# A change to a kernel

A Trainium2 kernel in raw Bass for eight cores. Each change is traced through the code before it is run; then its result is given, and at the end why.

## The inputs

From the reference program:

~~~python
kernel_name = 'mk_conv_preact_d2_conv_nhwc256_b5a441'
_drawn_inputs = setup_inputs
def setup_inputs(seed: int = 0):
    np.random.seed(seed)
    _w = jnp.asarray
    def _rec_inputs():
        import jax
        import jax.numpy as jnp
        _gk = jax.random.key(seed)
        x = -8.268e-05 + 0.9999 * jax.random.normal(jax.random.fold_in(_gk, 1), (16, 112, 112, 256), jnp.float32)
        return x
    x = _rec_inputs()
    def _L0_conv_setup():
        import jax, jax.numpy as jnp
        import numpy as np
        @jax.custom_vjp
        def ste_sign(x):
            return jnp.where(x >= 0, jnp.ones((), x.dtype), -jnp.ones((), x.dtype))
        def _ste_fwd(x):
            return (ste_sign(x), x)
        def _ste_bwd(x, g):
            return (g * (jnp.abs(x) <= 1).astype(g.dtype),)
        ste_sign.defvjp(_ste_fwd, _ste_bwd)
        key = jax.random.key(seed)
        k1, k2 = jax.random.split(key)
        x = jax.random.normal(k1, (16, 112, 112, 256), dtype=jnp.float32)
        kernel = jax.random.normal(k2, (3, 3, 256, 1), dtype=jnp.float32) * 0.1
        return {'x': x, 'kernel': kernel}
    _L0_conv_all = _L0_conv_setup()
    _L0_conv_in = {k: v for k, v in _L0_conv_all.items() if k in ('kernel', )}
    del _L0_conv_all
    def _L1_conv_setup():
        import jax, jax.numpy as jnp
        import numpy as np
        @jax.custom_vjp
        def ste_sign(x):
            return jnp.where(x >= 0, jnp.ones((), x.dtype), -jnp.ones((), x.dtype))
        def _ste_fwd(x):
            return (ste_sign(x), x)
        def _ste_bwd(x, g):
            return (g * (jnp.abs(x) <= 1).astype(g.dtype),)
        ste_sign.defvjp(_ste_fwd, _ste_bwd)
        key = jax.random.key(seed)
        k1, k2 = jax.random.split(key)
        x = jax.random.normal(k1, (16, 112, 112, 256), dtype=jnp.float32)
        kernel = jax.random.normal(k2, (3, 3, 256, 1), dtype=jnp.float32) * 0.1
        return {'x': x, 'kernel': kernel}
    _L1_conv_all = _L1_conv_setup()
    _L1_conv_in = {k: v for k, v in _L1_conv_all.items() if k in ('kernel', )}
    del _L1_conv_all
    return {
        "x": x,
        "L0_conv_kernel": _L0_conv_in["kernel"],
        "L1_conv_kernel": _L1_conv_in["kernel"],
    }
def setup_inputs(seed=0):
    import zlib
    import numpy as np
    out = dict(_drawn_inputs(seed))
    spreads = {}
    factors = {}
    for name, (base, spread) in spreads.items():
        noise = np.random.default_rng([zlib.crc32(name.encode()), seed]).standard_normal(out[name].shape)
        drawn = base * np.exp(spread * noise) if base else spread * noise
        out[name] = jnp.asarray(drawn.astype(out[name].dtype))
    for name, factor in factors.items():
        out[name] = (out[name] * factor).astype(out[name].dtype)
    return out
~~~

## The kernel

This version passes the check below.

~~~python
from contextlib import ExitStack
import numpy as np
import concourse.bass as bass
from concourse import mybir
from concourse.bass_utils import run_bass_kernel_spmd
ALU = mybir.AluOpType
ACT = mybir.ActivationFunctionType
F32 = mybir.dt.float32
BF16 = mybir.dt.bfloat16
FP8 = mybir.dt.float8e4
U32 = mybir.dt.uint32
BYTE = mybir.dt.uint8
NCORES = 8
N, H, W, C = 16, 112, 112, 256
GROUP = 8
CC = C // NCORES
GROUPS = CC // GROUP
ITEMS = GROUPS * N
BLOCK = 4
BLOCKS = ITEMS // BLOCK
LAYERS = 2
TAPS = 3
M = 128
PITCH = H + 1
BAND_ROW = TAPS * PITCH
CHANNEL_BANDS = LAYERS * BAND_ROW
GAP = M - PITCH + 1
FIRST_BANDS = GROUP * CHANNEL_BANDS
OTHERS_AT = FIRST_BANDS + GAP
BANDS = CC * CHANNEL_BANDS + GAP
BAND_W = BANDS + GAP
ROW_W = M + BANDS + M
BAND_ROWS = CC * LAYERS
FIRST_ROWS = GROUP * LAYERS
COPIES = 28
BUFFERS = 7
SLOTS = 4
SLOT_PITCH = 128
MEAN1_AT = W
MEANS0_AT = W + 1
PAIR = 2
AHEAD = 3
HALF = GROUP // 2
SINGLE_BLOCKS = 3
SINGLE = SINGLE_BLOCKS * BLOCK
LEAD = 6
BEFORE_ROWS = 2
BEFORE_BANDS = 4
BEFORE_OTHERS = 8
GAIN_FROM = 3
BY_SCALAR = (1, 3)
COMPARE_LEAD = 3
WARM_UP = (40, 14, 4)
RING = 2
SUMS = 16
PAIRS = SUMS // PAIR
STORE_ITEMS = 2
HALVED = 2
CONSTANTS = 2 + 2 * LAYERS
DMA = 16
def sign_conv_kernel(nc, x, k, out):
    band_rows = nc.dram_tensor("band_rows", [COPIES, ROW_W], BYTE, kind="Internal").ap()
    with ExitStack() as ctx:
        def sb(name, shape, dt):
            return ctx.enter_context(nc.sbuf_tensor(name, shape, dt))
        def sem(name):
            return ctx.enter_context(nc.semaphore(name))
        blocks = sb("blocks", [H, BUFFERS, BLOCK, GROUP, W], F32)
        bands = sb("bands", [H + 1, BAND_W], FP8)
        signs = [sb(f"signs{layer}", [H + layer, RING, GROUP, W + 2], BF16) for layer in range(LAYERS)]
        unread = [sb(f"unread{layer}", [H, RING, GROUP, W], BF16) for layer in range(LAYERS)]
        pair_sums = sb("pair_sums", [H, PAIRS, 1 + PAIR], F32)
        other_totals = sb("other_totals", [H, SUMS], F32)
        means0 = sb("means0", [H, 2, PAIR], F32)
        conv_sums = sb("conv_sums", [H, SUMS], F32)
        compared = sb("compared", [H, GROUP, W], BF16)
        averager = sb("averager", [H, H], F32)
        idle = sb("idle", [H, M], BF16)
        taps = sb("taps", [BAND_ROWS, TAPS, TAPS], F32)
        tap_rows = sb("tap_rows", [BAND_ROWS, BAND_ROW + 1], FP8)
        zeros = sb("zeros", [COPIES, M], FP8)
        tap_sums = sb("tap_sums", [BAND_ROWS, 3, TAPS], F32)
        sum_rows = sb("sum_rows", [BAND_ROWS, BAND_ROW + 1], FP8)
        slots = ctx.enter_context(nc.psum_tensor("slots", [M, SLOTS, GROUP, SLOT_PITCH], F32))
        taps_loaded = sem("taps_loaded")
        idle_set = sem("idle_set")
        zeros_set = sem("zeros_set")
        taps_signed = sem("taps_signed")
        taps_placed = sem("taps_placed")
        tap_sums_ready = sem("tap_sums_ready")
        sum_rows_ready = sem("sum_rows_ready")
        first_rows_stored = sem("first_rows_stored")
        other_rows_stored = sem("other_rows_stored")
        first_bands = sem("first_bands")
        other_bands = sem("other_bands")
        sums_row = sem("sums_row")
        constants_set = sem("constants_set")
        first_loaded = [sem(f"first_loaded{i}") for i in range(SINGLE)]
        loaded = [sem(f"loaded{b}") for b in range(BUFFERS)]
        stored = [sem(f"stored{b}") for b in range(BUFFERS)]
        image_sum_ready = sem("image_sum_ready")
        conv_sum_ready = sem("conv_sum_ready")
        own_mean0_ready = sem("own_mean0_ready")
        means_ready = sem("means_ready")
        means0_taken = sem("means0_taken")
        sign_ready = [sem("sign0_ready"), sem("sign1_ready")]
        conv_ready = [sem("conv0_ready"), sem("conv1_ready")]
        added = sem("added")
        totals_ready = sem("totals_ready")
        compared_ready = sem("compared_ready")
        def item(i):
            b, j = divmod(i, BLOCK)
            return blocks[:, b % BUFFERS, j, :, :]
        def slot(i):
            return slots[0:H, i % SLOTS, :, 0:W]
        def carried(i):
            return (i + AHEAD) // PAIR if (i + AHEAD) % PAIR == 0 and i + AHEAD < ITEMS else None
        def taken(i):
            return i // PAIR - SLOTS // PAIR + 1
        def mean1_of(i):
            return slots[0:H, i % SLOTS, 0, MEAN1_AT:MEAN1_AT + 1]
        def carried_means0(i):
            return slots[0:H, i % SLOTS, 0, MEANS0_AT:MEANS0_AT + PAIR]
        def mean1_and_carried(i):
            return slots[0:H, i % SLOTS, 0, MEAN1_AT:MEANS0_AT + PAIR]
        def own_mean0(i):
            return slots[0:H, i % SLOTS, 0, MEANS0_AT:MEANS0_AT + 1]
        def mean0_of(i):
            return means0[:, i // PAIR % 2, i % PAIR:i % PAIR + 1]
        def by_scalar(i):
            return SINGLE <= i < ITEMS and i % BLOCK in BY_SCALAR
        def image_sum(i):
            return pair_sums[:, i // PAIR % PAIRS, 1 + i % PAIR:2 + i % PAIR]
        def conv_sum(i):
            return conv_sums[:, i % SUMS:i % SUMS + 1]
        def total_of(i):
            if carried(i) is not None:
                return pair_sums[:, carried(i) % PAIRS, 0:1]
            return other_totals[:, i % SUMS:i % SUMS + 1]
        def total_and_carried(i):
            return pair_sums[:, carried(i) % PAIRS, :]
        def sign_of(layer, i):
            return signs[layer][0:H, i % RING, :, 1:W + 1]
        def valid(i):
            return 0 <= i < ITEMS
        def store_items(b):
            return STORE_ITEMS if b + 1 < BLOCKS else 1
        def parts(i):
            return [slice(0, GROUP)] if i < ITEMS - HALVED else [slice(0, HALF), slice(HALF, GROUP)]
        def parts_before(i):
            return i + max(0, i - (ITEMS - HALVED))
        def store_rows(queue, first, end, at, signal):
            queue.dma_start(
                band_rows[:, M + at:M + at + (end - first) * BAND_ROW].rearrange("r (c t) -> c r t", c=end - first),
                tap_rows[first:end, 0:BAND_ROW].bitcast(BYTE).unsqueeze(1).broadcast_to([end - first, COPIES, BAND_ROW])
            ).then_inc(signal, DMA)
        def store_zeros(queue, at, count, signal):
            queue.dma_start(band_rows[:, at:at + count], zeros[:, 0:count].bitcast(BYTE)).then_inc(signal, DMA)
        def load_bands(queue, first, end, signal):
            for h in range(0, H, COPIES):
                src = bass.AP(band_rows.tensor, M + 1 - h + first, [[ROW_W - 1, COPIES], [1, end - first]])
                queue.dma_start(bands[h:h + COPIES, first:end].bitcast(BYTE), src).then_inc(signal, DMA)
        block = ctx.enter_context(nc.Block())
        @block.sync
        def _(sp):
            def load(b):
                if b >= BUFFERS:
                    sp.wait_ge(stored[b % BUFFERS], b // BUFFERS * (BLOCK // STORE_ITEMS) * DMA)
                sp.dma_start(blocks[:, b % BUFFERS, :, :, :], x[b]).then_inc(loaded[b % BUFFERS], DMA)
            def load_first(i):
                sp.dma_start(item(i), x[i // BLOCK, :, i % BLOCK, :, :]).then_inc(first_loaded[i], DMA)
            def store(i, items, channels):
                b, j = divmod(i, BLOCK)
                sp.dma_start(out[b, :, j:j + items, channels, :], blocks[:, b % BUFFERS, j:j + items, channels, :]
                             ).then_inc(stored[b % BUFFERS], DMA)
            def load_sums(first, end, at):
                end_at = at + (end - first) * BAND_ROW
                sp.dma_start(bands[H:H + 1, at:end_at].bitcast(BYTE).rearrange("p (c t) -> p c t", c=end - first),
                             sum_rows[first:end, 0:BAND_ROW].bitcast(BYTE)).then_inc(sums_row, DMA)
                sp.dma_start(bands[H:H + 1, end_at:end_at + GAP].bitcast(BYTE), zeros[0:1, 0:GAP].bitcast(BYTE)
                             ).then_inc(sums_row, DMA)
            for i in range(BEFORE_ROWS):
                load_first(i)
            sp.wait_ge(first_rows_stored, 3 * DMA)
            for i in range(BEFORE_ROWS, BEFORE_BANDS):
                load_first(i)
            sp.wait_ge(sum_rows_ready, 3)
            load_sums(0, FIRST_ROWS, 0)
            load_sums(FIRST_ROWS, BAND_ROWS, OTHERS_AT)
            sp.wait_ge(first_bands, H // COPIES * DMA)
            for i in range(BEFORE_BANDS, BEFORE_OTHERS):
                load_first(i)
            store_zeros(sp, ROW_W - M, M, other_rows_stored)
            store_rows(sp, FIRST_ROWS, BAND_ROWS, OTHERS_AT, other_rows_stored)
            for i in range(BEFORE_OTHERS, SINGLE):
                load_first(i)
            sp.wait_ge(other_rows_stored, 2 * DMA)
            load_bands(sp, OTHERS_AT, BAND_W, other_bands)
            for b in range(SINGLE_BLOCKS, BUFFERS):
                load(b)
            for b in range(BLOCKS):
                count = store_items(b)
                for i in range(b * BLOCK, (b + 1) * BLOCK, count):
                    for part, channels in enumerate(parts(i)):
                        sp.wait_ge(added, parts_before(i) + count + part)
                        store(i, count, channels)
                if b >= 1 and b - 1 + BUFFERS < BLOCKS:
                    load(b - 1 + BUFFERS)
            for b in range(BUFFERS):
                sp.wait_ge(stored[b], sum(len(parts(i)) for c in range(b, BLOCKS, BUFFERS)
                                          for i in range(c * BLOCK, (c + 1) * BLOCK, store_items(c))) * DMA)
        @block.gpsimd
        def _(pool):
            nc.gpsimd.memset(signs[1][96:H + 1, :, :, :], 1.0).then_inc(constants_set, 1)
            fills = [(signs[layer][0:H, :, :, edge:edge + 1], beside)
                     for layer, beside in enumerate((0.0, 0.5)) for edge in (0, W + 1)]
            fills += [(averager[:, :], 1.0 / (H * W * GROUP))]
            for count, (where, value) in enumerate(fills):
                pool.wait_ge(constants_set, count + 1)
                nc.gpsimd.memset(where, value).then_inc(constants_set, 1)
            for i in range(ITEMS):
                pool.wait_ge(conv_sum_ready, i + 1)
                if i >= SUMS:
                    pool.wait_ge(means_ready, i - SUMS + 1)
                nc.gpsimd.tensor_tensor(total_of(i), image_sum(i), conv_sum(i), ALU.subtract).then_inc(totals_ready, 1)
        @block.scalar
        def _(act):
            def sum_image(i):
                b, j = divmod(i, BLOCK)
                if i < SINGLE:
                    act.wait_ge(first_loaded[i], DMA)
                elif j == 0:
                    whole = sum(c % BUFFERS == b % BUFFERS for c in range(SINGLE_BLOCKS, b + 1))
                    act.wait_ge(loaded[b % BUFFERS], whole * DMA)
                if i >= SUMS:
                    act.wait_ge(means_ready, i - SUMS + 1)
                if i >= RING:
                    act.wait_ge(image_sum_ready, i - RING + 1)
                nc.scalar.activation(unread[0][:, i % RING, :, :], item(i), ACT.Copy,
                                     accum_out=image_sum(i)).then_inc(image_sum_ready, 1)
            def sum_conv(i):
                act.wait_ge(conv_ready[0], i + 1)
                if i >= SUMS:
                    act.wait_ge(means_ready, i - SUMS + 1)
                if i >= RING:
                    act.wait_ge(conv_sum_ready, i - RING + 1)
                nc.scalar.activation(unread[1][:, i % RING, :, :], slot(i), ACT.Copy,
                                     accum_out=conv_sum(i)).then_inc(conv_sum_ready, 1)
            def take_means(i):
                act.wait_ge(means_ready, i + 1)
                nc.scalar.copy(means0[:, carried(i) % 2, :], carried_means0(i)).then_inc(means0_taken, 1)
            def compare(i):
                act.wait_ge(means0_taken, taken(i))
                if any(map(by_scalar, range(i))):
                    act.wait_ge(sign_ready[0], max(filter(by_scalar, range(i))) + 1)
                nc.scalar.activation(compared[:, :, :], item(i), ACT.Sign, bias=mean0_of(i), scale=-1.0
                                     ).then_inc(compared_ready, 1)
            act.dma_start(taps[:, :, :], k.rearrange("c l a b -> (c l) a b")).then_inc(taps_loaded, DMA)
            act.wait_ge(zeros_set, 2)
            store_zeros(act, 0, M, first_rows_stored)
            store_zeros(act, M + FIRST_BANDS, GAP, first_rows_stored)
            act.wait_ge(taps_placed, TAPS)
            store_rows(act, 0, FIRST_ROWS, 0, first_rows_stored)
            sum_image(0)
            act.wait_ge(first_rows_stored, 3 * DMA)
            load_bands(act, 0, OTHERS_AT - 1, first_bands)
            summed = SLOTS
            for i in range(1, summed):
                sum_image(i)
            for i in range(ITEMS):
                if i >= 1 and carried(i - 1) is not None:
                    take_means(i - 1)
                sum_conv(i)
                end = min(summed + (1 if i < GAIN_FROM else 2), i + 1 + LEAD, ITEMS)
                for j in range(summed, end):
                    sum_image(j)
                summed = end
                if by_scalar(i + COMPARE_LEAD):
                    compare(i + COMPARE_LEAD)
        @block.vector
        def _(dve):
            nc.vector.memset(idle[:, :].bitcast(U32), 0).then_inc(idle_set, 1)
            nc.vector.memset(tap_rows[:, :].bitcast(U32), 0).then_inc(zeros_set, 1)
            nc.vector.memset(zeros[:, :].bitcast(U32), 0).then_inc(zeros_set, 1)
            dve.wait_ge(taps_loaded, DMA)
            nc.vector.tensor_scalar(taps[:, :, :], taps[:, :, :], 0.0, 0.5,
                                    ALU.is_ge, ALU.subtract).then_inc(taps_signed, 1)
            dve.wait_ge(taps_signed, 1)
            dve.wait_ge(zeros_set, 2)
            row = tap_rows[:, 0:BAND_ROW].rearrange("c (d t) -> c d t", d=TAPS)
            for dy in range(TAPS):
                nc.vector.tensor_scalar(row[:, :, TAPS - 1 - dy], taps[:, dy, :],
                                        -4.0, None, ALU.mult, saturate=False).then_inc(taps_placed, 1)
            upper, lower, whole = (tap_sums[:, s, :] for s in range(3))
            nc.vector.tensor_tensor(upper, taps[:, 0, :], taps[:, 1, :], ALU.add).then_inc(tap_sums_ready, 1)
            nc.vector.tensor_tensor(lower, taps[:, 1, :], taps[:, 2, :], ALU.add).then_inc(tap_sums_ready, 1)
            dve.wait_ge(tap_sums_ready, 2)
            nc.vector.tensor_tensor(whole, upper, taps[:, 2, :], ALU.add).then_inc(tap_sums_ready, 1)
            dve.wait_ge(tap_sums_ready, 3)
            sums = sum_rows[:, 0:BAND_ROW].rearrange("c (d t) -> c d t", d=TAPS)
            nc.vector.tensor_scalar(sums, whole.unsqueeze(2).broadcast_to([BAND_ROWS, TAPS, PITCH]),
                                    2.0, None, ALU.mult, saturate=False).then_inc(sum_rows_ready, 1)
            dve.wait_ge(sum_rows_ready, 1)
            nc.vector.tensor_scalar(sums[:, :, 0], lower, 2.0, None, ALU.mult,
                                    saturate=False).then_inc(sum_rows_ready, 1)
            nc.vector.tensor_scalar(sums[:, :, H - 1], upper, 2.0, None, ALU.mult,
                                    saturate=False).then_inc(sum_rows_ready, 1)
            dve.wait_ge(constants_set, CONSTANTS)
            def sign0(i):
                if i < SLOTS:
                    dve.wait_ge(own_mean0_ready, i + 1)
                else:
                    dve.wait_ge(means0_taken, taken(i))
                if i >= RING:
                    dve.wait_ge(conv_ready[0], i - RING + 1)
                if by_scalar(i):
                    dve.wait_ge(compared_ready, sum(map(by_scalar, range(i + 1))))
                    nc.vector.tensor_scalar(sign_of(0, i), compared[:, :, :], 0.0, 0.5,
                                            ALU.is_le, ALU.subtract).then_inc(sign_ready[0], 1)
                else:
                    mean = own_mean0(i) if i < SLOTS else mean0_of(i)
                    nc.vector.tensor_scalar(sign_of(0, i), item(i), mean, 0.5,
                                            ALU.is_ge, ALU.subtract).then_inc(sign_ready[0], 1)
            def bit1(i):
                dve.wait_ge(means_ready, i + 1)
                if i >= RING:
                    dve.wait_ge(conv_ready[1], i - RING + 1)
                nc.vector.scalar_tensor_tensor(sign_of(1, i), slot(i), mean1_of(i), item(i),
                                               ALU.add, ALU.is_le).then_inc(sign_ready[1], 1)
            def add(i):
                for part, channels in enumerate(parts(i)):
                    dve.wait_ge(conv_ready[1], parts_before(i) + 1 + part)
                    nc.vector.tensor_tensor(item(i)[:, channels, :], item(i)[:, channels, :], slot(i)[:, channels, :],
                                            ALU.subtract).then_inc(added, 1)
            for t in range(-1, ITEMS + 3):
                if valid(t + 1):
                    sign0(t + 1)
                if valid(t - 2):
                    bit1(t - 2)
                if valid(t - 3):
                    add(t - 3)
        @block.tensor
        def _(pe):
            def warm_up(count):
                for _ in range(count):
                    nc.tensor.matmul(slots[:, SLOTS - 1, 0, :], idle[:, :], idle[:, :], start=True, stop=True,
                                     skip_group_check=True)
            def bring_own_mean0(i):
                pe.wait_ge(image_sum_ready, i + 1)
                nc.tensor.matmul(own_mean0(i), averager[:, :], image_sum(i),
                                 start=True, stop=True, skip_group_check=True).then_inc(own_mean0_ready, 1)
            def means(i):
                pe.wait_ge(totals_ready, i + 1)
                if carried(i) is None:
                    where, what = mean1_of(i), total_of(i)
                else:
                    pe.wait_ge(image_sum_ready, (carried(i) + 1) * PAIR)
                    where, what = mean1_and_carried(i), total_and_carried(i)
                nc.tensor.matmul(where, averager[:, :], what,
                                 start=False, stop=True, skip_group_check=True).then_inc(means_ready, 1)
            def take_slot(i):
                if i >= SLOTS:
                    pe.wait_ge(added, i - SLOTS + 1)
            def conv(layer, i):
                g = i // N
                if i == 0:
                    pe.wait_ge(first_bands, H // COPIES * DMA)
                    if layer == 1:
                        pe.wait_ge(sums_row, 4 * DMA)
                elif i == N:
                    pe.wait_ge(other_bands, H // COPIES * DMA)
                pe.wait_ge(sign_ready[layer], i + 1)
                for c in range(GROUP):
                    for dx in range(TAPS):
                        at = (((g * GROUP + c) * LAYERS + layer) * TAPS + dx) * PITCH + (GAP if g else 0)
                        last = nc.tensor.matmul(
                            slots[:, i % SLOTS, c, 0:W], bands[0:H + layer, at:at + M],
                            signs[layer][:, i % RING, c, dx:dx + W],
                            start=(layer == 0 and c % HALF == 0 and dx == 0), stop=(layer == 1 and dx == TAPS - 1),
                            skip_group_check=True)
                    if layer == 1 and any(c + 1 == channels.stop for channels in parts(i)):
                        last.then_inc(conv_ready[1], 1)
                if layer == 0:
                    last.then_inc(conv_ready[0], 1)
            pe.wait_ge(idle_set, 1)
            warm_up(WARM_UP[0])
            pe.wait_ge(constants_set, CONSTANTS)
            for i in range(len(WARM_UP) - 1):
                bring_own_mean0(i)
                warm_up(WARM_UP[i + 1])
            for t in range(ITEMS + 3):
                if valid(t - 3):
                    conv(1, t - 3)
                if valid(t):
                    take_slot(t)
                    conv(0, t)
                if t + 2 < SLOTS:
                    bring_own_mean0(t + 2)
                if valid(t - 1):
                    means(t - 1)
def build_program():
    nc = bass.Bass("TRN2", target_bir_lowering=False)
    x = nc.dram_tensor("x", [BLOCKS, H, BLOCK, GROUP, W], F32, kind="ExternalInput").ap()
    k = nc.dram_tensor("k", [CC, LAYERS, TAPS, TAPS], F32, kind="ExternalInput").ap()
    out = nc.dram_tensor("out", [BLOCKS, H, BLOCK, GROUP, W], F32, kind="ExternalOutput").ap()
    sign_conv_kernel(nc, x, k, out)
    return nc
def kernel(x, L0_conv_kernel, L1_conv_kernel):
    x = np.asarray(x).reshape(N // BLOCK, BLOCK, H, W, NCORES, GROUPS, GROUP).transpose(4, 5, 0, 2, 1, 6, 3)
    x = np.ascontiguousarray(x).reshape(NCORES, BLOCKS, H, BLOCK, GROUP, W)
    k = np.stack([np.asarray(a).reshape(TAPS, TAPS, C).transpose(2, 0, 1)
                  for a in (L0_conv_kernel, L1_conv_kernel)], axis=1)
    in_maps = [{"x": x[c], "k": np.ascontiguousarray(k[c * CC:(c + 1) * CC])} for c in range(NCORES)]
    res = run_bass_kernel_spmd(build_program(), in_maps, core_ids=list(range(NCORES)))
    out = np.stack([res.results[c]["out"] for c in range(NCORES)])
    out = out.reshape(NCORES, GROUPS, N // BLOCK, H, BLOCK, GROUP, W).transpose(2, 4, 3, 6, 0, 1, 5)
    return np.ascontiguousarray(out).reshape(N, H, W, C)
~~~

## The check

Each version is built for the chip and then run in the instruction-level simulator with its race detector on. The run must end, and the outputs must be finite and agree with the reference within bounds. A version can fail by a data race, a semaphore race, a deadlock, NaN or inf, wrong values, a read of memory that it has not written, or a refusal by the build. The simulator fills memory that was never written with NaN and refuses most reads of bytes that still belong to an earlier tile.

## Change 1, to the kernel above

~~~diff
--- before.py
+++ after.py
@@ -34,29 +34,27 @@
 FIRST_ROWS = GROUP * LAYERS
 COPIES = 28
 BUFFERS = 7
-SLOTS = 4
-SLOT_PITCH = 128
-MEAN1_AT = W
-MEANS0_AT = W + 1
 PAIR = 2
-AHEAD = 3
-HALF = GROUP // 2
+PAIRS = ITEMS // PAIR
+BLOCK_PAIRS = BLOCK // PAIR
+SLOTS = 2
+SLOT_PITCH = 256
+MEAN1_AT = PAIR * W
+MEANS0_AT = MEAN1_AT + PAIR
+HALVES = 2
+HALF = GROUP // HALVES
+BANK_CHANNELS = 512 // SLOT_PITCH
 SINGLE_BLOCKS = 3
 SINGLE = SINGLE_BLOCKS * BLOCK
-LEAD = 6
+LEAD = 4
 BEFORE_ROWS = 2
 BEFORE_BANDS = 4
 BEFORE_OTHERS = 8
-GAIN_FROM = 3
-BY_SCALAR = (1, 3)
-COMPARE_LEAD = 3
 WARM_UP = (40, 14, 4)
 RING = 2
-SUMS = 16
-PAIRS = SUMS // PAIR
-STORE_ITEMS = 2
-HALVED = 2
-CONSTANTS = 2 + 2 * LAYERS
+SUMS = 8
+HALVED = 1
+CONSTANTS = 7
 DMA = 16
 def sign_conv_kernel(nc, x, k, out):
     band_rows = nc.dram_tensor("band_rows", [COPIES, ROW_W], BYTE, kind="Internal").ap()
@@ -67,12 +65,11 @@
             return ctx.enter_context(nc.semaphore(name))
         blocks = sb("blocks", [H, BUFFERS, BLOCK, GROUP, W], F32)
         bands = sb("bands", [H + 1, BAND_W], FP8)
-        signs = [sb(f"signs{layer}", [H + layer, RING, GROUP, W + 2], BF16) for layer in range(LAYERS)]
+        signs = [sb(f"signs{layer}", [H + 1, RING, GROUP, PAIR, W + 2], BF16) for layer in range(LAYERS)]
         unread = [sb(f"unread{layer}", [H, RING, GROUP, W], BF16) for layer in range(LAYERS)]
-        pair_sums = sb("pair_sums", [H, PAIRS, 1 + PAIR], F32)
-        other_totals = sb("other_totals", [H, SUMS], F32)
-        means0 = sb("means0", [H, 2, PAIR], F32)
-        conv_sums = sb("conv_sums", [H, SUMS], F32)
+        pair_sums = sb("pair_sums", [H, SUMS, 2 * PAIR], F32)
+        means0 = sb("means0", [H, SLOTS, PAIR], F32)
+        conv_sums = sb("conv_sums", [H, SUMS, PAIR], F32)
         compared = sb("compared", [H, GROUP, W], BF16)
         averager = sb("averager", [H, H], F32)
         idle = sb("idle", [H, M], BF16)
@@ -93,7 +90,8 @@
         other_rows_stored = sem("other_rows_stored")
         first_bands = sem("first_bands")
         other_bands = sem("other_bands")
-        sums_row = sem("sums_row")
+        first_sums = sem("first_sums")
+        other_sums = sem("other_sums")
         constants_set = sem("constants_set")
         first_loaded = [sem(f"first_loaded{i}") for i in range(SINGLE)]
         loaded = [sem(f"loaded{b}") for b in range(BUFFERS)]
@@ -101,54 +99,50 @@
         image_sum_ready = sem("image_sum_ready")
         conv_sum_ready = sem("conv_sum_ready")
         own_mean0_ready = sem("own_mean0_ready")
+        totals_ready = sem("totals_ready")
         means_ready = sem("means_ready")
         means0_taken = sem("means0_taken")
-        sign_ready = [sem("sign0_ready"), sem("sign1_ready")]
-        conv_ready = [sem("conv0_ready"), sem("conv1_ready")]
+        compared_ready = sem("compared_ready")
+        sign0_ready = sem("sign0_ready")
+        conv0_ready = sem("conv0_ready")
+        sign1_ready = sem("sign1_ready")
+        conv1_ready = sem("conv1_ready")
         added = sem("added")
-        totals_ready = sem("totals_ready")
-        compared_ready = sem("compared_ready")
+        def pair(p):
+            b, q = divmod(p, BLOCK_PAIRS)
+            return blocks[:, b % BUFFERS, q * PAIR:(q + 1) * PAIR, :, :]
         def item(i):
-            b, j = divmod(i, BLOCK)
-            return blocks[:, b % BUFFERS, j, :, :]
-        def slot(i):
-            return slots[0:H, i % SLOTS, :, 0:W]
-        def carried(i):
-            return (i + AHEAD) // PAIR if (i + AHEAD) % PAIR == 0 and i + AHEAD < ITEMS else None
-        def taken(i):
-            return i // PAIR - SLOTS // PAIR + 1
+            return pair(i // PAIR)[:, i % PAIR, :, :]
+        def channels_of(half):
+            return slice(half * HALF, (half + 1) * HALF)
+        def slot_of(i):
+            j = i % PAIR
+            return slots[0:H, i // PAIR % SLOTS, :, j * W:(j + 1) * W]
+        def means1_and_carried(p):
+            return slots[0:H, p % SLOTS, 0, MEAN1_AT:MEANS0_AT + PAIR]
+        def means1(p):
+            return slots[0:H, p % SLOTS, 0, MEAN1_AT:MEANS0_AT]
         def mean1_of(i):
-            return slots[0:H, i % SLOTS, 0, MEAN1_AT:MEAN1_AT + 1]
-        def carried_means0(i):
-            return slots[0:H, i % SLOTS, 0, MEANS0_AT:MEANS0_AT + PAIR]
-        def mean1_and_carried(i):
-            return slots[0:H, i % SLOTS, 0, MEAN1_AT:MEANS0_AT + PAIR]
-        def own_mean0(i):
-            return slots[0:H, i % SLOTS, 0, MEANS0_AT:MEANS0_AT + 1]
+            at = MEAN1_AT + i % PAIR
+            return slots[0:H, i // PAIR % SLOTS, 0, at:at + 1]
+        def carried_means0(p):
+            return slots[0:H, p % SLOTS, 0, MEANS0_AT:MEANS0_AT + PAIR]
         def mean0_of(i):
-            return means0[:, i // PAIR % 2, i % PAIR:i % PAIR + 1]
+            if i < SLOTS * PAIR:
+                return slots[0:H, i // PAIR, i % PAIR * BANK_CHANNELS, MEANS0_AT:MEANS0_AT + 1]
+            return means0[:, i // PAIR % SLOTS, i % PAIR:i % PAIR + 1]
+        def image_sums(p):
+            return pair_sums[:, (p - SLOTS) % SUMS, PAIR:2 * PAIR]
+        def image_sum(i):
+            return image_sums(i // PAIR)[:, i % PAIR:i % PAIR + 1]
         def by_scalar(i):
-            return SINGLE <= i < ITEMS and i % BLOCK in BY_SCALAR
-        def image_sum(i):
-            return pair_sums[:, i // PAIR % PAIRS, 1 + i % PAIR:2 + i % PAIR]
-        def conv_sum(i):
-            return conv_sums[:, i % SUMS:i % SUMS + 1]
-        def total_of(i):
-            if carried(i) is not None:
-                return pair_sums[:, carried(i) % PAIRS, 0:1]
-            return other_totals[:, i % SUMS:i % SUMS + 1]
-        def total_and_carried(i):
-            return pair_sums[:, carried(i) % PAIRS, :]
-        def sign_of(layer, i):
-            return signs[layer][0:H, i % RING, :, 1:W + 1]
-        def valid(i):
-            return 0 <= i < ITEMS
-        def store_items(b):
-            return STORE_ITEMS if b + 1 < BLOCKS else 1
-        def parts(i):
-            return [slice(0, GROUP)] if i < ITEMS - HALVED else [slice(0, HALF), slice(HALF, GROUP)]
-        def parts_before(i):
-            return i + max(0, i - (ITEMS - HALVED))
+            return SLOTS * PAIR <= i < ITEMS and i % PAIR == 1
+        def scalar_signs(i):
+            return sum(map(by_scalar, range(i)))
+        def sign_of(layer, i, channels):
+            return signs[layer][0:H, i // PAIR % RING, channels, i % PAIR, 1:W + 1]
+        def halved(p):
+            return p >= PAIRS - HALVED
         def store_rows(queue, first, end, at, signal):
             queue.dma_start(
                 band_rows[:, M + at:M + at + (end - first) * BAND_ROW].rearrange("r (c t) -> c r t", c=end - first),
@@ -160,36 +154,34 @@
             for h in range(0, H, COPIES):
                 src = bass.AP(band_rows.tensor, M + 1 - h + first, [[ROW_W - 1, COPIES], [1, end - first]])
                 queue.dma_start(bands[h:h + COPIES, first:end].bitcast(BYTE), src).then_inc(signal, DMA)
+        def load_sums(queue, first, end, at, signal):
+            end_at = at + (end - first) * BAND_ROW
+            queue.dma_start(bands[H:H + 1, at:end_at].bitcast(BYTE).rearrange("p (c t) -> p c t", c=end - first),
+                            sum_rows[first:end, 0:BAND_ROW].bitcast(BYTE)).then_inc(signal, DMA)
+            queue.dma_start(bands[H:H + 1, end_at:end_at + GAP].bitcast(BYTE), zeros[0:1, 0:GAP].bitcast(BYTE)
+                            ).then_inc(signal, DMA)
         block = ctx.enter_context(nc.Block())
         @block.sync
         def _(sp):
             def load(b):
                 if b >= BUFFERS:
-                    sp.wait_ge(stored[b % BUFFERS], b // BUFFERS * (BLOCK // STORE_ITEMS) * DMA)
+                    sp.wait_ge(stored[b % BUFFERS], b // BUFFERS * BLOCK_PAIRS * DMA)
                 sp.dma_start(blocks[:, b % BUFFERS, :, :, :], x[b]).then_inc(loaded[b % BUFFERS], DMA)
             def load_first(i):
                 sp.dma_start(item(i), x[i // BLOCK, :, i % BLOCK, :, :]).then_inc(first_loaded[i], DMA)
-            def store(i, items, channels):
-                b, j = divmod(i, BLOCK)
-                sp.dma_start(out[b, :, j:j + items, channels, :], blocks[:, b % BUFFERS, j:j + items, channels, :]
+            def store(p, channels):
+                b, q = divmod(p, BLOCK_PAIRS)
+                sp.dma_start(out[b, :, q * PAIR:(q + 1) * PAIR, channels, :], pair(p)[:, :, channels, :]
                              ).then_inc(stored[b % BUFFERS], DMA)
-            def load_sums(first, end, at):
-                end_at = at + (end - first) * BAND_ROW
-                sp.dma_start(bands[H:H + 1, at:end_at].bitcast(BYTE).rearrange("p (c t) -> p c t", c=end - first),
-                             sum_rows[first:end, 0:BAND_ROW].bitcast(BYTE)).then_inc(sums_row, DMA)
-                sp.dma_start(bands[H:H + 1, end_at:end_at + GAP].bitcast(BYTE), zeros[0:1, 0:GAP].bitcast(BYTE)
-                             ).then_inc(sums_row, DMA)
             for i in range(BEFORE_ROWS):
                 load_first(i)
             sp.wait_ge(first_rows_stored, 3 * DMA)
             for i in range(BEFORE_ROWS, BEFORE_BANDS):
                 load_first(i)
-            sp.wait_ge(sum_rows_ready, 3)
-            load_sums(0, FIRST_ROWS, 0)
-            load_sums(FIRST_ROWS, BAND_ROWS, OTHERS_AT)
             sp.wait_ge(first_bands, H // COPIES * DMA)
             for i in range(BEFORE_BANDS, BEFORE_OTHERS):
                 load_first(i)
+            load_sums(sp, FIRST_ROWS, BAND_ROWS, OTHERS_AT, other_sums)
             store_zeros(sp, ROW_W - M, M, other_rows_stored)
             store_rows(sp, FIRST_ROWS, BAND_ROWS, OTHERS_AT, other_rows_stored)
             for i in range(BEFORE_OTHERS, SINGLE):
@@ -198,31 +190,35 @@
             load_bands(sp, OTHERS_AT, BAND_W, other_bands)
             for b in range(SINGLE_BLOCKS, BUFFERS):
                 load(b)
-            for b in range(BLOCKS):
-                count = store_items(b)
-                for i in range(b * BLOCK, (b + 1) * BLOCK, count):
-                    for part, channels in enumerate(parts(i)):
-                        sp.wait_ge(added, parts_before(i) + count + part)
-                        store(i, count, channels)
-                if b >= 1 and b - 1 + BUFFERS < BLOCKS:
+            for p in range(PAIRS):
+                if halved(p):
+                    for half in range(HALVES):
+                        sp.wait_ge(added, HALVES * p + half + 1)
+                        store(p, channels_of(half))
+                else:
+                    sp.wait_ge(added, HALVES * (p + 1))
+                    store(p, slice(0, GROUP))
+                b, q = divmod(p, BLOCK_PAIRS)
+                if q == BLOCK_PAIRS - 1 and b >= 1 and b - 1 + BUFFERS < BLOCKS:
                     load(b - 1 + BUFFERS)
             for b in range(BUFFERS):
-                sp.wait_ge(stored[b], sum(len(parts(i)) for c in range(b, BLOCKS, BUFFERS)
-                                          for i in range(c * BLOCK, (c + 1) * BLOCK, store_items(c))) * DMA)
+                sp.wait_ge(stored[b], sum(HALVES if halved(p) else 1 for p in range(PAIRS)
+                                          if p // BLOCK_PAIRS % BUFFERS == b) * DMA)
         @block.gpsimd
         def _(pool):
-            nc.gpsimd.memset(signs[1][96:H + 1, :, :, :], 1.0).then_inc(constants_set, 1)
-            fills = [(signs[layer][0:H, :, :, edge:edge + 1], beside)
-                     for layer, beside in enumerate((0.0, 0.5)) for edge in (0, W + 1)]
-            fills += [(averager[:, :], 1.0 / (H * W * GROUP))]
-            for count, (where, value) in enumerate(fills):
-                pool.wait_ge(constants_set, count + 1)
-                nc.gpsimd.memset(where, value).then_inc(constants_set, 1)
-            for i in range(ITEMS):
-                pool.wait_ge(conv_sum_ready, i + 1)
-                if i >= SUMS:
-                    pool.wait_ge(means_ready, i - SUMS + 1)
-                nc.gpsimd.tensor_tensor(total_of(i), image_sum(i), conv_sum(i), ALU.subtract).then_inc(totals_ready, 1)
+            nc.gpsimd.memset(signs[0][96:H + 1, :, :, :, :], -1.0).then_inc(constants_set, 1)
+            nc.gpsimd.memset(signs[1][96:H + 1, :, :, :, :], 1.0).then_inc(constants_set, 1)
+            pool.wait_ge(constants_set, 2)
+            for layer, beside in enumerate((-0.5, 0.5)):
+                for edge in (0, W + 1):
+                    nc.gpsimd.memset(signs[layer][0:H, :, :, :, edge:edge + 1], beside).then_inc(constants_set, 1)
+            nc.gpsimd.memset(averager[:, :], 1.0 / (H * W * GROUP)).then_inc(constants_set, 1)
+            for p in range(PAIRS):
+                pool.wait_ge(conv_sum_ready, PAIR * (p + 1))
+                if p >= SUMS:
+                    pool.wait_ge(means_ready, p - SUMS + 1)
+                nc.gpsimd.tensor_tensor(pair_sums[:, p % SUMS, 0:PAIR], image_sums(p), conv_sums[:, p % SUMS, :],
+                                        ALU.subtract).then_inc(totals_ready, 1)
         @block.scalar
         def _(act):
             def sum_image(i):
@@ -232,27 +228,28 @@
                 elif j == 0:
                     whole = sum(c % BUFFERS == b % BUFFERS for c in range(SINGLE_BLOCKS, b + 1))
                     act.wait_ge(loaded[b % BUFFERS], whole * DMA)
-                if i >= SUMS:
-                    act.wait_ge(means_ready, i - SUMS + 1)
+                if i // PAIR >= SUMS:
+                    act.wait_ge(totals_ready, i // PAIR - SUMS + 1)
                 if i >= RING:
                     act.wait_ge(image_sum_ready, i - RING + 1)
                 nc.scalar.activation(unread[0][:, i % RING, :, :], item(i), ACT.Copy,
                                      accum_out=image_sum(i)).then_inc(image_sum_ready, 1)
             def sum_conv(i):
-                act.wait_ge(conv_ready[0], i + 1)
-                if i >= SUMS:
-                    act.wait_ge(means_ready, i - SUMS + 1)
+                p = i // PAIR
+                act.wait_ge(conv0_ready, p + 1)
+                if p >= SUMS:
+                    act.wait_ge(totals_ready, p - SUMS + 1)
                 if i >= RING:
                     act.wait_ge(conv_sum_ready, i - RING + 1)
-                nc.scalar.activation(unread[1][:, i % RING, :, :], slot(i), ACT.Copy,
-                                     accum_out=conv_sum(i)).then_inc(conv_sum_ready, 1)
-            def take_means(i):
-                act.wait_ge(means_ready, i + 1)
-                nc.scalar.copy(means0[:, carried(i) % 2, :], carried_means0(i)).then_inc(means0_taken, 1)
+                nc.scalar.activation(unread[1][:, i % RING, :, :], slot_of(i), ACT.Copy,
+                                     accum_out=conv_sums[:, p % SUMS, i % PAIR:i % PAIR + 1]).then_inc(conv_sum_ready, 1)
+            def take_means0(p):
+                act.wait_ge(means_ready, p + 1)
+                nc.scalar.copy(means0[:, p % SLOTS, :], carried_means0(p)).then_inc(means0_taken, 1)
             def compare(i):
-                act.wait_ge(means0_taken, taken(i))
-                if any(map(by_scalar, range(i))):
-                    act.wait_ge(sign_ready[0], max(filter(by_scalar, range(i))) + 1)
+                act.wait_ge(means0_taken, i // PAIR - SLOTS + 1)
+                if scalar_signs(i):
+                    act.wait_ge(sign0_ready, max(filter(by_scalar, range(i))) + 1)
                 nc.scalar.activation(compared[:, :, :], item(i), ACT.Sign, bias=mean0_of(i), scale=-1.0
                                      ).then_inc(compared_ready, 1)
             act.dma_start(taps[:, :, :], k.rearrange("c l a b -> (c l) a b")).then_inc(taps_loaded, DMA)
@@ -264,19 +261,23 @@
             sum_image(0)
             act.wait_ge(first_rows_stored, 3 * DMA)
             load_bands(act, 0, OTHERS_AT - 1, first_bands)
-            summed = SLOTS
+            act.wait_ge(sum_rows_ready, 3)
+            load_sums(act, 0, FIRST_ROWS, 0, first_sums)
+            summed = SLOTS * PAIR
             for i in range(1, summed):
                 sum_image(i)
-            for i in range(ITEMS):
-                if i >= 1 and carried(i - 1) is not None:
-                    take_means(i - 1)
-                sum_conv(i)
-                end = min(summed + (1 if i < GAIN_FROM else 2), i + 1 + LEAD, ITEMS)
-                for j in range(summed, end):
-                    sum_image(j)
+            for p in range(PAIRS):
+                for j in range(PAIR):
+                    sum_conv(p * PAIR + j)
+                end = min(summed + 2 * PAIR, (p + 1 + LEAD) * PAIR, ITEMS)
+                for i in range(summed, end):
+                    sum_image(i)
                 summed = end
-                if by_scalar(i + COMPARE_LEAD):
-                    compare(i + COMPARE_LEAD)
+                if p + SLOTS < PAIRS:
+                    take_means0(p)
+                    for i in range((p + SLOTS) * PAIR, (p + SLOTS + 1) * PAIR):
+                        if by_scalar(i):
+                            compare(i)
         @block.vector
         def _(dve):
             nc.vector.memset(idle[:, :].bitcast(U32), 0).then_inc(idle_set, 1)
@@ -307,97 +308,108 @@
                                     saturate=False).then_inc(sum_rows_ready, 1)
             dve.wait_ge(constants_set, CONSTANTS)
             def sign0(i):
-                if i < SLOTS:
-                    dve.wait_ge(own_mean0_ready, i + 1)
+                p = i // PAIR
+                if p >= RING:
+                    dve.wait_ge(conv0_ready, p - RING + 1)
+                if by_scalar(i):
+                    dve.wait_ge(compared_ready, scalar_signs(i + 1))
+                    nc.vector.tensor_scalar(sign_of(0, i, slice(0, GROUP)), compared[:, :, :], 0.0, 1.0,
+                                            ALU.is_le, ALU.subtract).then_inc(sign0_ready, 1)
                 else:
-                    dve.wait_ge(means0_taken, taken(i))
-                if i >= RING:
-                    dve.wait_ge(conv_ready[0], i - RING + 1)
-                if by_scalar(i):
-                    dve.wait_ge(compared_ready, sum(map(by_scalar, range(i + 1))))
-                    nc.vector.tensor_scalar(sign_of(0, i), compared[:, :, :], 0.0, 0.5,
-                                            ALU.is_le, ALU.subtract).then_inc(sign_ready[0], 1)
-                else:
-                    mean = own_mean0(i) if i < SLOTS else mean0_of(i)
-                    nc.vector.tensor_scalar(sign_of(0, i), item(i), mean, 0.5,
-                                            ALU.is_ge, ALU.subtract).then_inc(sign_ready[0], 1)
-            def bit1(i):
-                dve.wait_ge(means_ready, i + 1)
-                if i >= RING:
-                    dve.wait_ge(conv_ready[1], i - RING + 1)
-                nc.vector.scalar_tensor_tensor(sign_of(1, i), slot(i), mean1_of(i), item(i),
-                                               ALU.add, ALU.is_le).then_inc(sign_ready[1], 1)
-            def add(i):
-                for part, channels in enumerate(parts(i)):
-                    dve.wait_ge(conv_ready[1], parts_before(i) + 1 + part)
-                    nc.vector.tensor_tensor(item(i)[:, channels, :], item(i)[:, channels, :], slot(i)[:, channels, :],
-                                            ALU.subtract).then_inc(added, 1)
-            for t in range(-1, ITEMS + 3):
-                if valid(t + 1):
-                    sign0(t + 1)
-                if valid(t - 2):
-                    bit1(t - 2)
-                if valid(t - 3):
-                    add(t - 3)
+                    if p < SLOTS:
+                        dve.wait_ge(own_mean0_ready, i + 1)
+                    else:
+                        dve.wait_ge(means0_taken, p - SLOTS + 1)
+                    nc.vector.tensor_scalar(sign_of(0, i, slice(0, GROUP)), item(i), mean0_of(i), 1.0,
+                                            ALU.is_ge, ALU.subtract).then_inc(sign0_ready, 1)
+            def bit1(p, half):
+                dve.wait_ge(means_ready, p + 1)
+                if p >= RING:
+                    dve.wait_ge(conv1_ready, HALVES * (p - RING + 1))
+                channels = channels_of(half)
+                for i in range(p * PAIR, (p + 1) * PAIR):
+                    nc.vector.scalar_tensor_tensor(sign_of(1, i, channels), slot_of(i)[:, channels, :], mean1_of(i),
+                                                   item(i)[:, channels, :], ALU.add, ALU.is_le).then_inc(sign1_ready, 1)
+            def add(p, half):
+                dve.wait_ge(conv1_ready, HALVES * p + half + 1)
+                channels = channels_of(half)
+                where = pair(p)[:, :, channels, :]
+                taken = slots[0:H, p % SLOTS, channels, 0:PAIR * W].rearrange("h c (j w) -> h j c w", j=PAIR)
+                nc.vector.tensor_tensor(where, where, taken, ALU.subtract).then_inc(added, 1)
+            for i in range(SLOTS * PAIR):
+                sign0(i)
+            for p in range(PAIRS):
+                for half in range(HALVES):
+                    bit1(p, half)
+                if p + SLOTS < PAIRS:
+                    for i in range((p + SLOTS) * PAIR, (p + SLOTS + 1) * PAIR):
+                        sign0(i)
+                for half in range(HALVES):
+                    add(p, half)
         @block.tensor
         def _(pe):
             def warm_up(count):
                 for _ in range(count):
-                    nc.tensor.matmul(slots[:, SLOTS - 1, 0, :], idle[:, :], idle[:, :], start=True, stop=True,
+                    nc.tensor.matmul(slots[:, SLOTS - 1, GROUP - 1, 0:M], idle[:, :], idle[:, :], start=True, stop=True,
                                      skip_group_check=True)
             def bring_own_mean0(i):
                 pe.wait_ge(image_sum_ready, i + 1)
-                nc.tensor.matmul(own_mean0(i), averager[:, :], image_sum(i),
+                nc.tensor.matmul(mean0_of(i), averager[:, :], image_sum(i),
                                  start=True, stop=True, skip_group_check=True).then_inc(own_mean0_ready, 1)
-            def means(i):
-                pe.wait_ge(totals_ready, i + 1)
-                if carried(i) is None:
-                    where, what = mean1_of(i), total_of(i)
+            def means(p):
+                pe.wait_ge(totals_ready, p + 1)
+                if p + SLOTS < PAIRS:
+                    pe.wait_ge(image_sum_ready, (p + SLOTS + 1) * PAIR)
+                    where, what = means1_and_carried(p), pair_sums[:, p % SUMS, :]
                 else:
-                    pe.wait_ge(image_sum_ready, (carried(i) + 1) * PAIR)
-                    where, what = mean1_and_carried(i), total_and_carried(i)
+                    where, what = means1(p), pair_sums[:, p % SUMS, 0:PAIR]
                 nc.tensor.matmul(where, averager[:, :], what,
                                  start=False, stop=True, skip_group_check=True).then_inc(means_ready, 1)
-            def take_slot(i):
-                if i >= SLOTS:
-                    pe.wait_ge(added, i - SLOTS + 1)
-            def conv(layer, i):
-                g = i // N
-                if i == 0:
-                    pe.wait_ge(first_bands, H // COPIES * DMA)
+            def conv(layer, p):
+                g = p * PAIR // N
+                if layer == 0:
+                    if p == 0:
+                        pe.wait_ge(first_bands, H // COPIES * DMA)
+                        pe.wait_ge(first_sums, 2 * DMA)
+                    elif p * PAIR == N:
+                        pe.wait_ge(other_bands, H // COPIES * DMA)
+                        pe.wait_ge(other_sums, 2 * DMA)
+                    pe.wait_ge(sign0_ready, (p + 1) * PAIR)
+                for half in range(HALVES):
                     if layer == 1:
-                        pe.wait_ge(sums_row, 4 * DMA)
-                elif i == N:
-                    pe.wait_ge(other_bands, H // COPIES * DMA)
-                pe.wait_ge(sign_ready[layer], i + 1)
-                for c in range(GROUP):
-                    for dx in range(TAPS):
-                        at = (((g * GROUP + c) * LAYERS + layer) * TAPS + dx) * PITCH + (GAP if g else 0)
-                        last = nc.tensor.matmul(
-                            slots[:, i % SLOTS, c, 0:W], bands[0:H + layer, at:at + M],
-                            signs[layer][:, i % RING, c, dx:dx + W],
-                            start=(layer == 0 and c % HALF == 0 and dx == 0), stop=(layer == 1 and dx == TAPS - 1),
-                            skip_group_check=True)
-                    if layer == 1 and any(c + 1 == channels.stop for channels in parts(i)):
-                        last.then_inc(conv_ready[1], 1)
+                        pe.wait_ge(sign1_ready, (HALVES * p + half + 1) * PAIR)
+                    elif p >= SLOTS:
+                        pe.wait_ge(added, HALVES * (p - SLOTS) + half + 1)
+                    for c in range(half * HALF, (half + 1) * HALF):
+                        for dx in range(TAPS):
+                            at = (((g * GROUP + c) * LAYERS + layer) * TAPS + dx) * PITCH + (GAP if g else 0)
+                            last = nc.tensor.matmul(
+                                slots[:, p % SLOTS, c, 0:PAIR * W], bands[:, at:at + M],
+                                signs[layer][:, p % RING, c, :, dx:dx + W],
+                                start=(layer == 0 and c % BANK_CHANNELS == 0 and dx == 0),
+                                stop=(layer == 1 and dx == TAPS - 1), skip_group_check=True)
+                    if layer == 1:
+                        last.then_inc(conv1_ready, 1)
                 if layer == 0:
-                    last.then_inc(conv_ready[0], 1)
+                    last.then_inc(conv0_ready, 1)
             pe.wait_ge(idle_set, 1)
             warm_up(WARM_UP[0])
             pe.wait_ge(constants_set, CONSTANTS)
-            for i in range(len(WARM_UP) - 1):
-                bring_own_mean0(i)
-                warm_up(WARM_UP[i + 1])
-            for t in range(ITEMS + 3):
-                if valid(t - 3):
-                    conv(1, t - 3)
-                if valid(t):
-                    take_slot(t)
-                    conv(0, t)
-                if t + 2 < SLOTS:
-                    bring_own_mean0(t + 2)
-                if valid(t - 1):
-                    means(t - 1)
+            bring_own_mean0(0)
+            warm_up(WARM_UP[1])
+            bring_own_mean0(1)
+            warm_up(WARM_UP[2])
+            conv(0, 0)
+            bring_own_mean0(2)
+            bring_own_mean0(3)
+            conv(0, 1)
+            means(0)
+            for p in range(PAIRS):
+                conv(1, p)
+                if p + 1 < PAIRS:
+                    means(p + 1)
+                if p + SLOTS < PAIRS:
+                    conv(0, p + SLOTS)
 def build_program():
     nc = bass.Bass("TRN2", target_bir_lowering=False)
     x = nc.dram_tensor("x", [BLOCKS, H, BLOCK, GROUP, W], F32, kind="ExternalInput").ap()
~~~

### Trace

1. Hunks in order.
 - Constants: SLOTS 4 to 2, SLOT_PITCH 128 to 256, means at columns 224 to 227, SUMS 8, CONSTANTS 7.
 - Buffers: `signs` gains a PAIR dimension and now has row H for both layers; `pair_sums` and `conv_sums` are reshaped.
 - Semaphores: `sums_row` splits into `first_sums` and `other_sums`; sign and conv semaphores are renamed.
 - Helpers index by pair, and `load_sums` takes a queue.
 - sync: `sp.wait_ge(sum_rows_ready, 3)` and both old loads go; one `load_sums(sp, FIRST_ROWS, ...)` appears after the `first_bands` wait. Stores go by pair.
 - gpsimd: fills are regrouped and totals go by pair.
 - scalar: gains the `sum_rows_ready` wait and the first `load_sums`; `take_means0` follows the image sums.
 - vector: bits and adds go by half. tensor: convolutions cover two images, with per-half waits.

2. Space. `signs` grows from 7296 to 14592 bytes per partition; `blocks` takes 100352 and `bands` 21728, so the total stays far below the limit. `slots` is 2*8*256*4 = 16384 bytes, exactly all 8 banks. A bank holds 2 channels. One matmul writes 224 fp32 columns, at 0 to 223 or 256 to 479 of its bank, so it stays inside.

3. Does the layer 0 arithmetic survive? Signs become `is_ge` minus 1.0, which is s/2 - 1/2, with s = ±1. Bands hold -4t. The product is -2ts + 2t. Row H holds -1.0 against 2*whole, giving -2 times the sum of t. These cancel to -2ts, as before. The edge value -0.5 is s = 0, and also cancels. Layer 1 keeps bits 0/1, edge 0.5 and row 1.0. The values agree.

4. Constants count: 2 memsets, then 4 edges, then the averager = 7. The edges wait for 2, and both of the first increments are needed for that. Edge columns 0 and 113 are disjoint. Row 112 keeps -1.0 because later writes cover `0:H`. This closes.

5. Accumulation bits. `start` falls on channels 0, 2, 4, 6, one per bank, at dx = 0. Own means sit at column 226 of channel 0 or 2: banks 0 and 1 for pair 0, banks 4 and 5 for pair 1. conv(0,0) waits for `sign0_ready` 2, so DVE has read both means before the bits are cleared. means(0) then finds columns 224 to 227 clear and overwrites. Warm-up uses bank 7, which conv(0,1) clears later.

6. Sums ring. image_sums(2) lies in entry 0, columns 2:4, beside total(0). means(0) waits for `image_sum_ready` 6. ACT sums 4 items first, then sum_conv(0) and (1) after `conv0_ready` 1, then items 4 to 7, so 6 is reached. Pair 8 writes entry 6 after totals_ready 1; its earlier holder, pair 0, was read by total(0). Pair 10 writes entry 0 after totals_ready 3; conv(0,2) precedes that total and sits behind means(0) on PE, so that read is done. Last trip: means(31) uses only `0:PAIR`. No cycle appears.

7. Who orders `sum_rows` before its readers? DVE writes it with three `tensor_scalar` instructions, each `.then_inc(sum_rows_ready, 1)`. Reader one is on ACT: `act.wait_ge(sum_rows_ready, 3)`, then the first load. That reader is covered.

8. Reader two is on SP: `load_sums(sp, FIRST_ROWS, BAND_ROWS, OTHERS_AT, other_sums)`, reading `sum_rows[16:64]`. SP's waits before it are `first_rows_stored` 48 and `first_bands` 64. `first_rows_stored` comes from ACT DMAs behind `zeros_set` 2 and `taps_placed` 3. DVE increments `taps_placed` before the tap sums and before any write of `sum_rows`. `first_bands` comes from `load_bands(act, ...)`, issued before ACT reaches its `sum_rows_ready` wait. So no path leads from the three DVE writes to SP's DMA. In time the DVE work probably finishes long before the DMA round trips, but nothing orders the pair. This is a race between the DVE writes and a DMA read.

9. `tap_rows` and `zeros`, which SP also reads, are covered through `taps_placed` and `zeros_set` by way of `first_rows_stored`. PE waits for `other_sums` 32 at pair 8, which covers the destination but not the source.

10. Bank sharing. bit1(p, 1) reads `mean1_of(i)`, column 224 or 225 of channel 0, in the slot's first bank. conv(1, p) half 0 waits only for `sign1_ready` (2p+1)*2; for p = 0 that is 2, met by bit1(0, 0). Its matmuls write channels 0 and 1 in that same bank while DVE may be reading the mean for half 1. The columns differ, but the Trainium skill's PSUM page says two engines on one bank and quadrant collide whatever the columns. Nothing orders them.

11. take_means0(p) is a second such access. ACT reads columns 226 and 227 of that bank after `means_ready` p+1 only. bit1(p, 0) waits for the same value, and conv(1, p) does not wait for `means0_taken`. In the old code sign0(i+3), ahead of bit1(i) on DVE, waited for that copy. Now the wait follows both halves of bit1. ACT's read is therefore unordered against PE's writes of the bank.

12. The adds: add(p, 0) reads the slot's first two banks after its half is done, while half 1 writes the other two. conv(0, p+2) half 0 waits for `added` 2p+1. Store waits 2(p+1), and 63 then 64 at the end, match. Reloads wait for two stores per block. `means0` entry p%2 is rewritten after `means_ready` p+1, behind the pair's signs. These close.

13. Weighing. Values, counts and operand shapes hold, and no deadlock appears. SP's read of `sum_rows` lacks any ordering on every schedule and is met in the prologue. The bank overlaps of steps 10 and 11 follow in the main loop and are the same kind of fault. The forecast is a data race, first on `sum_rows`.

Verdict before the run: it fails with a data race (chance of passing: 4 in 100).

### Result

The version failed with a data race.

~~~text
RaceCondition: Single-core race (core 0)
READ(sum_rows) without proper synchronization with prior op WRITE(sum_rows) which is DVE instruction #11, but this READ is only synchronized with DVE instructions through #7. The current op is SDMA packets on HWDGE queue of SP (qSPDynamicHW) engines 0,1,2,3,4,5,6,7,8,9,10,11,12,13,14,15 (#8 on engine 0).
Prior Instruction I-881 : DVE TensorScalarPtr out=[dt.float8e4@sum_rows_set:[[340, 64], [1, 339]]] in=[dt.float32@tap_sums_set+6:[[9, 64], [1, 3], [0, 113]], 2] op0=AluOpType.mult reverse0=False op1=AluOpType.bypass reverse1=False apply_transpose=False is_tensor_scalar_addr=False is_scalar_tensor_tensor=False is_tensor_tensor_scan=False negate_second_output=False  update:S[sum_rows_ready]++1
Current Instruction I-56 :  SP DMACopy out=[dt.uint8@bands_set+2438976:[[21728, 1], [339, 48], [1, 339]]] in=[dt.uint8@sum_rows_set+5440:[[340, 48], [1, 1], [1, 339]]] queue=qSPDynamicHW mode=Copy oob_is_err=True cce_op=AluOpType.bypass single_packet=False ant_dge_precooked=False  update:S[other_sums]+=16
~~~

## Trying a fix

Step 8: I-56, SP's `other_sums` load of `sum_rows`, is synchronized only through DVE #7, not write #11 (I-881); SP needs `sum_rows_ready` 3. Steps 10 and 11 get mended too: means move to the slot's last bank, and bits wait for `means0_taken`.

~~~diff
--- before.py
+++ after.py
@@ -120,12 +120,12 @@
             return slots[0:H, i // PAIR % SLOTS, :, j * W:(j + 1) * W]
         def means1_and_carried(p):
-            return slots[0:H, p % SLOTS, 0, MEAN1_AT:MEANS0_AT + PAIR]
+            return slots[0:H, p % SLOTS, GROUP - 1, MEAN1_AT:MEANS0_AT + PAIR]
         def means1(p):
-            return slots[0:H, p % SLOTS, 0, MEAN1_AT:MEANS0_AT]
+            return slots[0:H, p % SLOTS, GROUP - 1, MEAN1_AT:MEANS0_AT]
         def mean1_of(i):
             at = MEAN1_AT + i % PAIR
-            return slots[0:H, i // PAIR % SLOTS, 0, at:at + 1]
+            return slots[0:H, i // PAIR % SLOTS, GROUP - 1, at:at + 1]
         def carried_means0(p):
-            return slots[0:H, p % SLOTS, 0, MEANS0_AT:MEANS0_AT + PAIR]
+            return slots[0:H, p % SLOTS, GROUP - 1, MEANS0_AT:MEANS0_AT + PAIR]
         def mean0_of(i):
             if i < SLOTS * PAIR:
@@ -182,4 +182,5 @@
             for i in range(BEFORE_BANDS, BEFORE_OTHERS):
                 load_first(i)
+            sp.wait_ge(sum_rows_ready, 3)
             load_sums(sp, FIRST_ROWS, BAND_ROWS, OTHERS_AT, other_sums)
             store_zeros(sp, ROW_W - M, M, other_rows_stored)
@@ -325,4 +326,6 @@
             def bit1(p, half):
                 dve.wait_ge(means_ready, p + 1)
+                if p + SLOTS < PAIRS:
+                    dve.wait_ge(means0_taken, p + 1)
                 if p >= RING:
                     dve.wait_ge(conv1_ready, HALVES * (p - RING + 1))
~~~

SP now follows all three `sum_rows` writes, which depend on none of its later loads. Convolution half 0 writes two banks while bits of half 1 read the other two. The start on channel 6 clears the moved mean columns. `take_means0(p)` waits for no bit of pair p, so the new DVE wait closes no cycle. The remaining risk is a fault elsewhere that the first race hid. Chance of passing: 88 in 100.

The patched version passed the check.

The check reports no fault in the patched version. As the patch also changes the mean columns and a DVE wait, the pass does not show what the check would have reported with the SP wait alone. The patched version was not run on a chip. The new SP wait cures the race, and the split load stays. The mean and `means0_taken` hunks had no run of their own, so their need is unproven by the check. The `means0_taken` wait gives up the overlap of `bit1(p, half)` with `take_means0(p)`; moving the means adds no wait. The SP wait could also stand earlier, before the `first_bands` wait.

## Why change 1 failed

The rule that decides: a DMA must be ordered behind every write by another engine of the bytes that it reads, by waits of the engine that issues it. A wait on another engine helps only if the issuing engine waits, directly or through others, for a signal that follows that wait.

The Trainium skill's architecture page calls unsynced concurrent access to the same memory a real hazard. Before the change one SP wait stood ahead of both loads and protected them. On a chip DVE would likely finish during the band DMAs, but nothing guarantees it; not run.

The trace in hindsight. The forecast was right. Step 8 decided it, by following both of SP's waits back to a signal that DVE gives before it writes `sum_rows`. Its remark that DVE "probably finishes" first is a guess about time that the result does not settle.

Steps 10 and 11 named further faults beside `conv(1, p)`. The printed waits support both, and the Trainium skill's PSUM page makes them collisions. The failing run reported `sum_rows` and says nothing of them. The patched version mends them together with the race, so its pass does not show whether the check would have reported them.

To carry over. When a shared load is split between two queues, check that each queue still waits for the producer's semaphore, and trace any substitute wait back to the exact producer instruction that it covers.
